# A change to a kernel

A Trainium2 kernel in raw Bass for eight cores. Each change is traced through the code before it is run; then its result is given, and at the end why.

## The inputs

From the reference program:

~~~python
kernel_name = 'mk_seq_postln_d1_jaxref_1024_f1c22a'
~~~

The reference program's inputs, by name, type and shape, before any split over the cores:

~~~text
L0_attn_src: float32 [2, 8192, 1024]
L0_attn_ln1_g: float32 [1024]
L0_attn_ln1_b: float32 [1024]
L0_attn_ln2_g: float32 [1024]
L0_attn_ln2_b: float32 [1024]
L0_attn_W1: float32 [1024, 4096]
L0_attn_b1: float32 [4096]
L0_attn_W2: float32 [4096, 1024]
L0_attn_b2: float32 [1024]
L0_ffn_Wg: float32 [8, 1024]
L0_ffn_bg: float32 [8]
L0_ffn_w1: float32 [8, 2048, 1024]
L0_ffn_w2: float32 [8, 1024, 1024]
~~~

## The kernel

This version passes the check below. Parts that the changes do not touch are left out, as marked.

~~~python
import numpy as np
import ml_dtypes
import concourse.bass as bass
import concourse.mybir as mybir
from concourse.bass_utils import run_bass_kernel_spmd
F32 = mybir.dt.float32
BF16 = mybir.dt.bfloat16
I32 = mybir.dt.int32
U32 = mybir.dt.uint32
AF = mybir.ActivationFunctionType
ALU = mybir.AluOpType
AX = mybir.AxisListType
NCORES = 8
T = 2048
HALO = 256
TH = T + 2 * HALO
D = 1024
DC = 8
H = 16
S = 8192
DFF = 4096
NHC = DFF // 128
NT = T // 128
NKT = TH // 128
NB = NT // 2
NU = NT * 8
E = 8
MDFF = 2048
LN_EPS = 1e-5
CAP = 640
CT = CAP // 128
CH = CAP // 2
CA = 512
NES = 6
LAG = 3
CB = CAP - CA
TA = CA // 128
NSLOT = E * CAP
ROW = 1088
NOS = 5
NXG = 3
HBANK = (4, 5, 0, 1)
BIG = 4096.0
W_CT = 512
W_F = 520
W_S = 528
W_T = 536
PRE = (0, 1, 2, 4, 6)
SBUF_BASE = 16512
SBUF_END = 229376 - 64
class Bump:
    def __init__(self, lo, hi):
        self.at, self.hi = lo, hi
    def take(self, nbytes):
        o = (self.at + 31) // 32 * 32
        self.at = o + nbytes
        assert self.at <= self.hi, (self.at, self.hi)
        return o
class Builder:
# ... lines 60 to 62 left out
        self.te, self.ve, self.se, self.sy, self.ge = nc.tensor, nc.vector, nc.scalar, nc.sync, nc.gpsimd
# ... lines 64 to 79 left out
        self.dve_ffn()
        self.moe()
    def dram(self):
        nc = self.nc
        def ext(name, shape, dt=F32):
            return nc.dram_tensor(name, shape, dt, kind="ExternalInput").ap()
        self.d_srcTB = ext("srcTB", [NKT, 128, DC, 128])
        self.d_srcP = ext("srcP", [TH, D])
        self.d_w1 = ext("w1", [D, DFF])
        self.d_w2 = ext("w2", [DFF, D])
        self.d_b1T = ext("b1T", [128, NHC])
        self.d_rows = ext("rows", [5, D])
        self.d_bg = ext("bg", [1, E])
        self.d_wgT = ext("wgT", [D, E])
        self.d_mw1 = ext("mw1", [E, D, MDFF])
        self.d_mw2 = ext("mw2", [E, D, D])
        self.d_ident = ext("identm", [128, 128], BF16)
# ... lines 97 to 100 left out
        self.d_out = nc.dram_tensor("out", [T, D], F32, kind="ExternalOutput").ap()
        self.d_y = nc.dram_tensor("y_d", [T, D], F32, kind="Internal").ap()
        self.d_acc = nc.dram_tensor("acc_d", [T, D], F32, kind="Internal").ap()
        self.d_pw1 = nc.dram_tensor("pw1_d", [len(PRE), 128, DC, MDFF], BF16, kind="Internal").ap()
        self.d_pw2 = nc.dram_tensor("pw2_d", [len(PRE), 128, DC, D], BF16, kind="Internal").ap()
        self.d_xg = nc.dram_tensor("xg_d", [NSLOT, ROW // 2], I32, kind="Internal").ap()
    def sbuf(self):
        nc = self.nc
        def at(name, shape, dt, off):
            return nc.alloc_sbuf_tensor_at(name, shape, dt, offset=off).ap()
        cb = Bump(SBUF_BASE, SBUF_BASE + 4352)
        def con(name, shape, dt):
            n = int(np.prod(shape[1:])) * (2 if dt == BF16 else 4)
            return at(name, shape, dt, cb.take(n))
        self.IDENT = con("ident_s", [128, 128], BF16)
# ... lines 116 to 124 left out
        self.VONES = con("vones_s", [128, NKT], BF16)
# ... lines 126 to 139 left out
        self.RD = [con(f"rd{k}_s", [128, 6], F32) for k in range(2)]
# ... lines 141 to 160 left out
        RO = W2O + 65536
# ... lines 162 to 167 left out
        self.G1 = at("g1_s", [128, D], F32, g1o)
        self.B1 = at("b1_s", [128, D], F32, b1o)
        self.UBF = at("ubf", [128, D], BF16, nb.take(2048))
        RA = nb.at
        a = Bump(RA, SBUF_END)
        self.SRCB = at("srcb", [128, 7, DC, 128], BF16, a.take(7 * 2048))
        self.VTOK = at("vtok", [128, 7, H, 65], BF16, a.take(7 * 2080))
        self.SF = at("sf", [128, 6, D], F32, a.take(6 * 4096))
        x = Bump(W2O + 49152, W2O + 65536)
        self.ES = at("es", [128, NES, 1280], BF16, x.take(NES * 2560))
        self.TMP = at("tmpa", [128, 2, 384], F32, a.take(2 * 1536))
        self.ONESF = at("onesf_s", [1, 128], F32, a.take(512))
        self.IDENTF = at("identf_s", [128, 128], F32, a.take(512))
        self.UB2 = [self.UBF, at("ubf2", [128, D], BF16, RA)]
        UTO = RA + 7 * 2048 + 7 * 2080 + 4096
# ... lines 183 to 192 left out
        b.at = UTO
# ... lines 194 to 219 left out
        XGR = [at(f"xgs{k}", [128, CT, ROW // 2 - W_CT], I32, r.take(lists)) for k in range(NXG)]
# ... lines 221 to 228 left out
        self.FSG = at("fsg", [128, 512], BF16, f.take(1024))
        self.FO = at("fo", [128, D], F32, f.take(4096))
        self.PS = nc.alloc_psum_tensor("ps", [128, 8, 512], F32).ap()
        self.PSB = self.PS.bitcast(BF16)
    def sems(self):
        sem = self.nc.alloc_semaphore
        self.c_key = [sem(f"c_key{k}") for k in range(7)]
        self.c_row = [sem(f"c_row{k}") for k in range(6)]
        self.c_ident, self.c_const, self.c_ffc, self.c_b2, self.c_g2 = (
            sem("c_" + x) for x in ("ident", "const", "ffc", "b2", "g2"))
        self.c_w1, self.c_w2, self.c_init = sem("c_w1"), sem("c_w2"), sem("c_init")
        self.c_y = [sem(f"c_y{k}") for k in range(3)]
        self.c_u = [sem(f"c_u{k}") for k in range(4)]
        self.p_ub = sem("p_ub")
        self.c_acc = [sem(f"c_acc{k}") for k in range(4)]
        self.c_res = [sem(f"c_res{k}") for k in range(2)]
        self.c_sc = [sem(f"c_sc{k}") for k in range(3)]
        self.c_pw = [sem(f"c_pw{k}") for k in range(len(PRE))]
        self.c_e1 = [sem(f"c_e1{k}") for k in range(2)]
        self.c_e2 = [sem(f"c_e2{k}") for k in range(2)]
        self.c_d1 = [sem(f"c_d1{k}") for k in range(2)]
        self.c_d2 = [sem(f"c_d2{k}") for k in range(2)]
        self.c_xg = [sem(f"c_xg{k}") for k in range(NXG)]
        self.c_za, self.c_xga, self.c_zb, self.c_xgb = (sem("c_" + x) for x in ("za", "xga", "zb", "xgb"))
        self.c_z, self.v_xt = sem("c_z"), sem("v_xt")
        self.c_ga = [sem(f"c_ga{k}") for k in range(8)]
        self.c_gs = [sem(f"c_gs{k}") for k in range(8)]
        self.c_os = [sem(f"c_os{k}") for k in range(NOS)]
        self.v_own = sem("v_own")
        self.t_max, self.v_max = sem("t_max"), sem("v_max")
        self.t_s4, self.t_s, self.s_p, self.v_mask, self.t_pv = (
            sem(x) for x in ("t_s4", "t_s", "s_p", "v_mask", "t_pv"))
        self.v_div, self.v_y, self.p_val = sem("v_div"), sem("v_y"), sem("p_val")
        self.v_var = [sem(f"v_var{k}") for k in range(3)]
        self.p_rs = [sem(f"p_rs{k}") for k in range(3)]
        self.v_u, self.s_ub, self.t_ut, self.s_ut = (sem(x) for x in ("v_u", "s_ub", "t_ut", "s_ut"))
        self.v_hii, self.v_b2, self.p_res = sem("v_hii"), sem("v_b2"), sem("p_res")
        self.t_h, self.s_h, self.t_ff, self.t_q = (sem(x) for x in ("t_h", "s_h", "t_ff", "t_q"))
        self.v_ff, self.v_res, self.v_x = sem("v_ff"), sem("v_res"), sem("v_x")
        self.s_hi, self.v_lo, self.t_hi, self.s_hiT, self.t_gh, self.t_lo, self.s_loT, self.t_g = (
            sem(x) for x in ("s_hi", "v_lo", "t_hi", "s_hiT", "t_gh", "t_lo", "s_loT", "t_g"))
        self.v_df, self.s_ex, self.v_ind, self.t_cnt, self.v_cum, self.v_slot = (
            sem(x) for x in ("v_df", "s_ex", "v_ind", "t_cnt", "v_cum", "v_slot"))
        self.v_flag, self.p_zero = sem("v_flag"), sem("p_zero")
        self.t_gate, self.t_up, self.s_silu, self.v_ab, self.t_o = (
            sem(x) for x in ("t_gate", "t_up", "s_silu", "v_ab", "t_o"))
        self.v_acc, self.v_mvar, self.p_mrs, self.v_out = (sem(x) for x in ("v_acc", "v_mvar", "p_mrs", "v_out"))
    def own(self, ins):
        self.n_own += 1
        ins.then_inc(self.v_own, 1)
        self.ve.wait_ge(self.v_own, self.n_own)
    def preload_set(self, name):
        from concourse.hw_specs import get_activation_tables
        names = list(get_activation_tables(self.nc.m.arch).keys())
        self.se.add_instruction(mybir.InstLoadActFuncSet(
            name=self.nc.get_next_instruction_name(), act_func_set_id=names.index(name),
            ins=[], outs=[]))
    def stats(self, k, src, var_ready):
        ve = self.ve
        ve.bn_stats(self.ST[k][:, 0:6], src[:, 0:512])
        self.own(ve.bn_stats(self.ST[k][:, 6:12], src[:, 512:1024]))
        self.own(ve.bn_aggr(self.MV[k], self.ST[k]))
        ve.tensor_scalar_add(self.VE[k], self.MV[k][:, 1:2], LN_EPS).then_inc(var_ready, 1)
    def rstd(self, k, ready):
        self.ge.tensor_tensor(self.RS[k], self.VE[k], self.MH, ALU.pow).then_inc(ready, 1)
    def sp_attention(self):
        sy = self.sy
        sy.dma_start(out=self.IDENT, in_=self.d_ident).then_inc(self.c_ident, 16)
        sy.dma_start(out=self.VONES, in_=self.d_vones).then_inc(self.c_const, 16)
        sy.dma_start(out=self.TRI, in_=self.d_tri).then_inc(self.c_const, 16)
        for kt in (2, 0):
            sy.wait_ge(self.c_key[kt], 16)
        for kt in range(6):
            self.load_row(kt)
        for kt in (6, 7):
            sy.wait_ge(self.p_val, kt - 5)
            self.load_row(kt)
        for i in range(NT):
            sy.wait_ge(self.v_y, 3 * i + 3)
            sy.dma_start(out=self.d_y[128 * i:128 * i + 128, :],
                         in_=self.SF[:, (i + 2) % 6]).then_inc(self.c_y[i % 3], 16)
            if i == 0:
                for out, in_ in ((self.SUT, self.d_sut), (self.B1T, self.d_b1T), (self.MISC, self.d_misc),
                                 (self.WG, self.d_wgT.rearrange("(c p) e -> p c e", p=128)),
                                 (self.BG, self.d_bg.broadcast_to([128, E])),
                                 (self.G1, self.d_rows[0:1, :].broadcast_to([128, D])),
                                 (self.B1, self.d_rows[1:2, :].broadcast_to([128, D]))):
                    sy.dma_start(out=out, in_=in_).then_inc(self.c_ffc, 16)
            if i + 8 < NKT:
                sy.wait_ge(self.c_y[i % 3], 16 * (i // 3 + 1))
                self.load_row(i + 8)
            if i in (3, 4):
                self.load_u(i - 3)
    def load_row(self, kt):
        self.sy.dma_start(out=self.SF[:, kt % 6],
                          in_=self.d_srcP[128 * kt:128 * kt + 128, :]).then_inc(self.c_row[kt % 6], 16)
    def load_u(self, t):
        sy = self.sy
        sy.wait_ge(self.c_y[t % 3], 16 * (t // 3 + 1))
        sy.dma_start(out=self.U[t % 4], in_=self.d_y[128 * t:128 * t + 128, :]).then_inc(self.c_u[t % 4], 16)
    def pool_attention(self):
        ge = self.ge
        for kt in (2, 0, 1, 3, 4):
            self.load_key(kt)
        ge.wait_ge(self.c_const, 32)
        for kt in range(3):
            self.build_v(kt)
        self.load_key(5)
        for kt in range(3, 5):
            self.build_v(kt)
        self.load_key(6)
        for i in range(NT):
            if i + 5 < NKT:
                if i >= 2:
                    ge.wait_ge(self.t_pv, 8 * (i - 1))
                self.build_v(i + 5)
            if i >= 1 and i + 6 < NKT:
                ge.wait_ge(self.t_s, 8 * i)
                self.load_key(i + 6)
            if i < 12:
                self.load_w(i)
            elif i >= 14:
                self.load_w(i - 2)
            if i == 14:
                for t in (0, 1):
                    ge.wait_ge(self.v_var[0], t + 1)
                    self.rstd(t, self.p_rs[0])
        self.pool_ub()
    def pool_ub(self):
        ge = self.ge
        ge.wait_ge(self.t_s, NU - 8)
        for t in (0, 1):
            ge.wait_ge(self.v_u, t + 1)
            ge.tensor_copy(self.UB2[t], self.U[t]).then_inc(self.p_ub, 1)
    def load_key(self, kt):
        self.ge.dma_start(out=self.SRCB[:, kt % 7], in_=self.d_srcTB[kt]).then_inc(self.c_key[kt % 7], 16)
    def build_v(self, kt):
        ge, sl = self.ge, kt % 7
        ge.wait_ge(self.c_row[kt % 6], 16 * (kt // 6 + 1))
        ge.tensor_copy(self.VTOK[:, sl, :, 64:65], self.VONES[:, kt:kt + 1].unsqueeze(1).broadcast_to([128, H, 1]))
        ge.tensor_copy(self.VTOK[:, sl, :, 0:64],
                       self.SF[:, kt % 6].rearrange("p (h d) -> p h d", h=H)).then_inc(self.p_val, 1)
    def load_w(self, i):
        if i < 8:
            r = self.d_w1.rearrange("(c p) n -> p c n", p=128)
            self.ge.dma_start(out=self.W1[:, i, :], in_=r[:, i, :]).then_inc(self.c_w1, 16)
        else:
            j = 4 * (i - 8)
            r = self.d_w2.rearrange("(c p) n -> p c n", p=128)
            self.ge.dma_start(out=self.W2[:, j:j + 4, :], in_=r[:, j:j + 4, :]).then_inc(self.c_w2, 16)
    def act_attention(self):
        se = self.se
        self.preload_set("exp_and_others")
        se.wait_ge(self.v_max, 4)
        for n in range(NU):
            b0 = 3 * (n % 2)
            se.wait_ge(self.t_s, n + 1)
            if n >= NES:
                se.wait_ge(self.t_pv, n - NES + 1)
            src = bass.AP(self.PS.tensor, self.PS.offset + 512 * b0, [[4096, 128], [896, 2], [1, 640]])
            se.activation(self.ES[:, n % NES, :].rearrange("p (h k) -> p h k", h=2), src, AF.Exp,
                          bias=self.NEGM).then_inc(self.s_p, 1)
        se.wait_ge(self.p_val, NKT)
        for t in (0, 1):
            se.wait_ge(self.t_ut, t + 1)
            se.copy(self.UT[:, :, 128 * t:128 * t + 128],
                    self.PSB[:, t, :].rearrange("p (c n) -> p c n", c=DC)).then_inc(self.s_ut, 1)
    def pe_attention(self):
        te, PS = self.te, self.PS
        for k in range(4):
            te.wait_ge(self.c_key[k], 16)
        te.matmul(PS[:, 0, :], self.SRCB[0:64, 2, 0, :], self.SRCB[0:64, 0:4, 0, :],
                  start=True, stop=True).then_inc(self.t_max, 1)
        te.wait_ge(self.v_max, 2)
        te.matmul(PS[0:1, 1, 0:128], self.MROW, self.IDENTF, is_transpose=True,
                  start=True, stop=True).then_inc(self.t_max, 1)
        te.wait_ge(self.v_max, 3)
        te.matmul(PS[:, 1, 0:1], self.ONESF, self.MROW[0:1, :], start=True, stop=True).then_inc(self.t_max, 1)
        te.wait_ge(self.v_max, 4)
        for n in range(NU + LAG):
            if n < NU:
                self.pe_scores(n)
            if n >= LAG:
                self.pe_values(n - LAG)
            if n - NU in (0, 1):
                t = n - NU
                te.wait_ge(self.s_p, NU - 1)
                te.wait_ge(self.p_ub, t + 1)
                self.pe_turn(t, self.UB2[t], self.t_ut)
    def pe_scores(self, n):
        te, PS = self.te, self.PS
        i, hp = divmod(n, 8)
        b0 = 3 * (n % 2)
        if hp == 0:
            for j in range(5):
                te.wait_ge(self.c_key[(i + j) % 7], 16 * ((i + j) // 7 + 1))
        if n >= 2:
            te.wait_ge(self.s_p, n - 1)
        for x, (j, hf) in enumerate(((4, 0), (1, 1), (0, 0), (2, 1), (1, 0), (3, 1), (2, 0), (4, 1), (3, 0), (0, 1))):
            col = 896 * hf + 128 * j
            if x == 9:
                te.wait_ge(self.t_s4, n + 1)
            mm = te.matmul(PS[:, b0 + col // 512, col % 512:col % 512 + 128],
                           self.SRCB[64 * hf:64 * hf + 64, (i + j) % 7, hp, :],
                           self.SRCB[64 * hf:64 * hf + 64, (i + 2) % 7, hp, :], start=True, stop=True)
            if x == 0:
                mm.then_inc(self.t_s4, 1)
            if x == 9:
                mm.then_inc(self.t_s, 1)
    def pe_values(self, n):
        te, PS = self.te, self.PS
        i, hp = divmod(n, 8)
        g = 3 * i + hp // 3
        if hp == 0:
            te.wait_ge(self.p_val, i + 5)
        if hp % 3 == 0 and g >= 2:
            te.wait_ge(self.v_div, g - 1)
        te.wait_ge(self.v_mask, n + 1)
        for hf in range(2):
            c0 = 65 * (2 * (hp % 3) + hf)
            for j in range(5):
                mm = te.matmul(PS[:, 6 + g % 2, c0:c0 + 65],
                               self.ES[:, n % NES, 640 * hf + 128 * j:640 * hf + 128 * j + 128],
                               self.VTOK[:, (i + j) % 7, 2 * hp + hf, :], start=(j == 0), stop=(j == 4))
        mm.then_inc(self.t_pv, 1)
    def dve_attention(self):
        ve, PS = self.ve, self.PS
        ve.memset(self.ONESF, 1.0)
        ve.memset(self.ONESB, 1.0)
        ve.memset(self.MH, -0.5)
        ve.memzero(self.CZ)
        ve.memset(self.CO, 1.0)
        ve.wait_ge(self.c_ident, 16)
        ve.tensor_copy(self.IDENTF, self.IDENT).then_inc(self.v_max, 1)
        ve.wait_ge(self.t_max, 1)
        ve.tensor_reduce(self.MROW, PS[:, 0, :], AX.X, ALU.max).then_inc(self.v_max, 1)
        ve.wait_ge(self.t_max, 2)
        ve.tensor_reduce(self.MROW[0:1, :], PS[0:1, 1, 0:128], AX.X, ALU.max).then_inc(self.v_max, 1)
        ve.wait_ge(self.t_max, 3)
        ve.tensor_scalar(self.NEGM, PS[:, 1, 0:1], -1.0, 24.0, ALU.mult, ALU.add).then_inc(self.v_max, 1)
        ve.wait_ge(self.c_const, 32)
        for n in range(NU + 4):
            if 1 <= n < NU + 1:
                self.dve_mask(n - 1)
            if n >= 4 and n % 8 in (6, 1, 3):
                self.dve_divide(n - 4)
            if n == NU - 12:
                for t in (0, 1):
                    ve.wait_ge(self.c_u[t], 16)
                    self.stats(t, self.U[t], self.v_var[0])
            if n == NU - 8:
                ve.wait_ge(self.c_ffc, 112)
                self.affine(0)
            if n == NU - 4:
                self.affine(1)
    def dve_mask(self, n):
        tri = self.TRI.unsqueeze(1).broadcast_to([128, 2, 2, 128])
        e = bass.AP(self.ES.tensor, self.ES.offset + (n % NES) * 1280, [[1280 * NES, 128], [640, 2], [512, 2], [1, 128]])
        self.ve.wait_ge(self.s_p, n + 1)
        self.ve.tensor_mul(e, e, tri).then_inc(self.v_mask, 1)
    def dve_divide(self, n):
        ve = self.ve
        i, hp = divmod(n, 8)
        g, h0 = 3 * i + hp // 3, 6 * (hp // 3)
        nh, k = (6 if hp != 7 else 4), (3 * i + hp // 3) % 2
        p = self.PS[:, 6 + k, 0:65 * nh].rearrange("p (h c) -> p h c", c=65)
        ve.wait_ge(self.t_pv, n + 1)
        self.own(ve.reciprocal(self.RD[k][:, 0:nh], p[:, :, 64]))
        tmp = self.TMP[:, k, 0:64 * nh].rearrange("p (h c) -> p h c", c=64)
        ve.tensor_mul(tmp, p[:, :, 0:64],
                      self.RD[k][:, 0:nh].unsqueeze(2).broadcast_to([128, nh, 64])).then_inc(self.v_div, 1)
        ve.wait_ge(self.v_div, g + 1)
        ve.wait_ge(self.c_row[(i + 2) % 6], 16 * ((i + 2) // 6 + 1))
        ve.wait_ge(self.p_val, i + 3)
        y = self.SF[:, (i + 2) % 6, 64 * h0:64 * (h0 + nh)]
        ve.tensor_add(y, y, self.TMP[:, k, 0:64 * nh]).then_inc(self.v_y, 1)
    def affine(self, t):
        ve, k, u = self.ve, t % 2, self.U[t % 4]
        self.own(ve.scalar_tensor_tensor(u, u, self.MV[k][:, 0:1], self.G1, ALU.subtract, ALU.mult))
        ve.wait_ge(self.p_rs[0], t + 1)
        ve.scalar_tensor_tensor(u, u, self.RS[k], self.B1, ALU.mult, ALU.add).then_inc(self.v_u, 1)
    def sp_ffn(self):
        sy = self.sy
        self.attention_done(sy)
        self.rows_stored(sy)
        sy.dma_start(out=self.B2F, in_=self.d_rows[4:5, :].broadcast_to([3, D])).then_inc(self.c_b2, 16)
        for o, r in ((self.G2, 2), (self.B2L, 3)):
            sy.dma_start(out=o, in_=self.d_rows[r:r + 1, :].broadcast_to([128, D])).then_inc(self.c_g2, 16)
        sy.wait_ge(self.t_ut, 2)
        self.load_u(2)
# ... lines 519 to 522 left out
        for b in range(NB):
            if b > 0:
                self.sp_post(2 * b - 1)
                if b + 1 < NB:
                    for t in (2 * b + 2, 2 * b + 3):
# ... lines 528 to 530 left out
                        self.load_u(t)
            if b + 1 == NB:
                self.sp_first()
            self.sp_post(2 * b)
        self.sp_post(NT - 1)
    def attention_done(self, eng):
        eng.wait_ge(self.t_pv, NU)
        eng.wait_ge(self.s_p, NU)
        eng.wait_ge(self.v_y, 3 * NT)
        eng.wait_ge(self.v_u, 2)
    def rows_stored(self, eng):
        for t in range(NT - 3, NT):
            eng.wait_ge(self.c_y[t % 3], 16 * (t // 3 + 1))
    def load_res(self, t):
        self.sy.dma_start(out=self.SB[t % 2], in_=self.d_srcP[HALO + 128 * t:HALO + 128 * t + 128, :]
                          ).then_inc(self.c_res[t % 2], 16)
    def sp_post(self, t):
        sy = self.sy
        sy.wait_ge(self.v_x, t + 1)
        sy.dma_start(out=self.d_acc[128 * t:128 * t + 128, :], in_=self.U[t % 4]).then_inc(self.c_acc[t % 4], 16)
        if t + 2 < NT:
            sy.wait_ge(self.v_res, t + 1)
            self.load_res(t + 2)
    def sp_first(self):
        sy = self.sy
# ... lines 556 to 558 left out
        self.load_xga()
        sy.wait_ge(self.t_h, NB * NHC)
        self.load_za()
        self.sp_w1e(0)
# ... lines 563 to 566 left out
    def pool_ffn(self):
        ge = self.ge
# ... lines 569 to 575 left out
        for b in range(NB):
            if b > 0:
                self.pool_post(2 * b - 1)
                self.scatter(2 * b - 2)
                if b + 1 < NB:
                    self.pool_prep(2 * b + 2)
                self.scatter(2 * b - 1)
                if b + 1 < NB:
                    self.pool_prep(2 * b + 3)
                    for x in range(2):
                        self.precast(n)
                        n += 1
            else:
                self.pool_prep(2)
                self.pool_prep(3)
            if b + 1 == NB:
                self.pool_first()
            self.pool_post(2 * b)
# ... lines 594 to 605 left out
        ge = self.ge
# ... lines 607 to 619 left out
    def gather(self, e, t, rows, last):
        gi = CT * e + t
        self.ge.indirect_dma_start(
            out=self.GA[gi % 8], out_offset=None, in_=rows,
            in_offset=bass.IndirectOffsetOnAxis(ap=self.XG[e][:, t, W_T - W_CT:W_T - W_CT + 1], axis=0),
            bounds_check=last, oob_is_err=False).then_inc(self.c_ga[gi % 8], 16)
    def pool_res(self, t):
        ge = self.ge
        ge.wait_ge(self.c_res[t % 2], 16 * (t // 2 + 1))
        ge.tensor_add(self.SB[t % 2], self.SB[t % 2], self.B2L).then_inc(self.p_res, 1)
    def pool_prep(self, t):
        self.ge.wait_ge(self.v_var[0], t + 1)
        self.rstd(t % 2, self.p_rs[0])
    def pool_post(self, t):
        ge = self.ge
        ge.wait_ge(self.v_var[1], t + 1)
        self.rstd(2 + t % 2, self.p_rs[1])
        ge.wait_ge(self.v_var[2], t + 1)
        self.rstd(2 + t % 2, self.p_rs[2])
        if t + 2 < NT:
            self.pool_res(t + 2)
    def precast(self, n):
        x, part = divmod(n, 6)
        if part < 4:
            lo = 2 * part
            out = self.d_pw1[x][:, lo:lo + 2, :]
            in_ = self.d_mw1[PRE[x]].rearrange("(c p) n -> p c n", p=128)[:, lo:lo + 2, :]
        else:
            lo = 4 * (part - 4)
            out = self.d_pw2[x][:, lo:lo + 4, :]
            in_ = self.d_mw2[PRE[x]].rearrange("(c p) n -> p c n", p=128)[:, lo:lo + 4, :]
        self.ge.dma_start(out=out, in_=in_).then_inc(self.c_pw[x], 16)
    def scatter(self, t):
        ge = self.ge
        ge.wait_ge(self.v_slot, t + 1)
        ge.wait_ge(self.s_hi, t + 1)
        ge.wait_ge(self.c_init, 16)
        for a in range(2):
            ge.indirect_dma_start(
                out=self.d_xg, out_offset=bass.IndirectOffsetOnAxis(ap=self.SI[t % 3][:, a:a + 1], axis=0),
                in_=self.HII[t % 3], in_offset=None, bounds_check=self.r_slot, oob_is_err=False
            ).then_inc(self.c_sc[t % 3], 16)
    def act_ffn(self):
        se = self.se
# ... lines 664 to 701 left out
    def act_cast(self, t):
        se = self.se
        se.wait_ge(self.v_u, t + 1)
        se.wait_ge(self.t_ut, t)
        se.copy(self.UBF, self.U[t % 4]).then_inc(self.s_ub, 1)
    def act_ut(self, t):
        se, c = self.se, 128 * (t % 2)
        se.wait_ge(self.t_ut, t + 1)
        se.copy(self.UT[:, :, c:c + 128],
                self.PSB[:, 3, :].rearrange("p (c n) -> p c n", c=DC)).then_inc(self.s_ut, 1)
    def act_hi(self, t):
        se = self.se
        se.wait_ge(self.v_x, t + 1)
        if t >= 3:
            se.wait_ge(self.c_sc[t % 3], 32 * (t // 3))
        if t % 3 == 1:
            se.wait_ge(self.c_init, 16)
        se.copy(self.HI[t % 3][:, 0:D], self.U[t % 4]).then_inc(self.s_hi, 1)
    def act_hiT(self, t):
        se = self.se
        se.wait_ge(self.t_hi, t + 1)
        if t > 0:
            se.wait_ge(self.t_g, t)
        se.copy(self.HT, self.PSB[:, 3, :].rearrange("p (c n) -> p c n", c=DC)).then_inc(self.s_hiT, 1)
    def act_loT(self, t):
        se = self.se
        se.wait_ge(self.t_lo, t + 1)
        se.wait_ge(self.t_gh, t + 1)
        se.copy(self.HT, self.PSB[:, 3, :].rearrange("p (c n) -> p c n", c=DC)).then_inc(self.s_loT, 1)
    def act_gate(self, t):
        self.se.wait_ge(self.v_df, t + 1)
        self.se.activation(self.G["ex"], self.G["df"], AF.Tanh, scale=0.5).then_inc(self.s_ex, 1)
# ... lines 734 to 749 left out
    def act_silu_a(self, j):
        se = self.se
        se.wait_ge(self.t_gate, j + 1)
        if j >= 2:
            se.wait_ge(self.v_ab, j - 1)
        se.activation(self.SG[j % 2][:, 0:CA], self.PS[:, j % 2, :], AF.Silu).then_inc(self.s_silu, 1)
    def pe_ffn(self):
        te, PS = self.te, self.PS
# ... lines 758 to 817 left out
    def pe_turn(self, bank, src, done):
        for dc in range(DC):
            mm = self.te.matmul(self.PSB[:, bank, 128 * dc:128 * dc + 128], src[:, 128 * dc:128 * dc + 128], self.IDENT,
                                is_transpose=True, start=True, stop=True)
        mm.then_inc(done, 1)
    def pe_hi(self, t):
        te = self.te
        te.wait_ge(self.s_hi, t + 1)
        if t > 0:
            te.wait_ge(self.s_loT, t)
        if t + 2 < NT:
            te.wait_ge(self.s_ut, min(t // 2 * 2 + 4, NT))
        self.pe_turn(3, self.HI[t % 3], self.t_hi)
    def pe_lo(self, t):
        te = self.te
        te.wait_ge(self.s_hiT, t + 1)
        if t > 0:
            te.wait_ge(self.v_cum, t)
        for dc in range(DC):
            mm = te.matmul(self.PS[:, 2, 0:16], self.HT[:, dc, :], self.WGC[:, dc, :], start=(dc == 0), stop=False)
        mm.then_inc(self.t_gh, 1)
        te.wait_ge(self.v_lo, t + 1)
        self.pe_turn(3, self.LO, self.t_lo)
    def pe_gate(self, t):
        te = self.te
        te.wait_ge(self.s_loT, t + 1)
        for dc in range(DC):
            mm = te.matmul(self.PS[:, 2, 0:8], self.HT[:, dc, :], self.WGC[:, dc, 0:8], start=False,
                           stop=(dc == DC - 1))
        mm.then_inc(self.t_g, 1)
    def pe_count(self, t):
        te = self.te
        te.wait_ge(self.v_ind, t + 1)
        te.matmul(self.PS[:, 2, 16:24], self.SUT, self.G["ind"], start=True, stop=True)
        te.matmul(self.PS[:, 2, 24:32], self.ONESB, self.G["ind"], start=False, stop=True,
                  skip_group_check=True).then_inc(self.t_cnt, 1)
    def pe_first(self):
        te, PS = self.te, self.PS
        pa, pb = NT - 2, NT - 1
        self.wait_w1(0)
        te.wait_ge(self.v_xt, TA)
        te.wait_ge(self.s_h, NB * NHC)
        te.wait_ge(self.v_ff, pa + 1)
        for j in range(DC):
# ... lines 862 to 894 left out
    def pe_rows(self, e, t, bank, n0):
        te = self.te
        for f in range(DC):
            te.wait_ge(self.v_ab, n0 + f + 1)
            for hf in range(2):
                mm = te.matmul(self.PS[:, bank + hf, :], self.AB[:, f, 128 * t:128 * t + 128],
                               self.W2E[e % 2][:, f, 512 * hf:512 * hf + 512], start=(f == 0), stop=(f == DC - 1))
        mm.then_inc(self.t_o, 1)
    def dve_ffn(self):
        ve = self.ve
# ... lines 905 to 949 left out
    def dve_prep(self, t):
        self.ve.wait_ge(self.c_u[t % 4], 16 * (t // 4 + 1))
        self.stats(t % 2, self.U[t % 4], self.v_var[0])
        self.affine(t)
    def dve_post(self, t):
        ve = self.ve
# ... lines 956 to 990 left out
    def dve_ab_a(self, j):
        ve = self.ve
        ve.wait_ge(self.s_silu, j + 1)
        ve.wait_ge(self.t_up, j + 1)
        ve.tensor_mul(self.AB[:, j, 0:CA], self.SG[j % 2][:, 0:CA], self.PS[:, 4 + j % 2, :]).then_inc(self.v_ab, 1)
    def dve_lo(self, t):
        ve = self.ve
        ve.wait_ge(self.s_hi, t + 1)
        if t > 0:
            ve.wait_ge(self.t_lo, t)
        ve.tensor_sub(self.LO, self.U[t % 4], self.HI[t % 3][:, 0:D]).then_inc(self.v_lo, 1)
    def dve_turn(self, out, z, m):
        self.ve.transpose(
            out[:, :, 128 * m:128 * m + 128].rearrange("p j (g b) -> p g j b", b=32),
            z[:, 4 * m:4 * m + 4, :].rearrange("p g (j b) -> p g j b", b=32)).then_inc(self.v_xt, 1)
    def dve_gate(self, t):
        ve, g, PS = self.ve, self.G, self.PS
# ... lines 1008 to 1017 left out
        ve.tensor_tensor(g["mm"][:, 0:1], g["ixf"][:, 0:1], g["ixf"][:, 1:2], ALU.min)
        self.own(ve.tensor_tensor(g["mm"][:, 1:2], g["ixf"][:, 0:1], g["ixf"][:, 1:2], ALU.max))
# ... lines 1020 to 1026 left out
        else:
            ve.wait_ge(self.v_hii, 1 if t % 3 == 0 else 4)
        ve.tensor_scalar(hii[:, W_F:W_F + 16].rearrange("p (a e) -> p a e", a=2), g["ohm"],
                         self.MISC[:, 32 + t:33 + t], BIG, ALU.mult, ALU.add)
# ... lines 1031 to 1038 left out
        ve, g, PS = self.ve, self.G, self.PS
        ve.wait_ge(self.t_cnt, t + 1)
        self.own(ve.tensor_add(g["sl"], PS[:, 2, 16:24], self.BASEC))
# ... lines 1042 to 1050 left out
    def moe(self):
        nc, ve, g = self.nc, self.ve, self.G
        ve.wait_ge(self.v_cum, NT)
        ve.wait_ge(self.v_slot, NT)
        self.own(ve.tensor_sub(g["sl"], self.BASEC, self.MISC[:, 24:32]))
        self.own(ve.tensor_tensor(g["sl"][:, 0:1], g["sl"][:, 0:1], self.CNTA, ALU.max))
        self.own(ve.tensor_reduce(g["df"], g["sl"], AX.X, ALU.max))
        ve.tensor_scalar(self.FLAG, g["df"], float(CAP), None, ALU.is_gt).then_inc(self.v_flag, 1)
        for eng in (self.te, ve, self.se, self.sy, self.ge):
            eng.wait_ge(self.v_flag, 1)
        over = nc.values_load(self.FLAG[0:1, 0:1], min_val=0, max_val=1,
                              skip_runtime_bounds_check_because="written as 0 or 1 by is_gt")
# ... lines 1063 to 1071 left out
        with nc.Else():
# ... lines 1073 to 1076 left out
            self.dve_experts()
    def ffn_done(self, eng):
        eng.wait_ge(self.t_ff, NT)
        eng.wait_ge(self.v_cum, NT)
        eng.wait_ge(self.s_loT, NT)
        for k in range(3):
            eng.wait_ge(self.c_sc[k], 32 * len(range(k, NT, 3)))
        for k in range(4):
            eng.wait_ge(self.c_acc[k], 4 * NT)
    def rows_scattered(self, eng):
        for k in range(3):
            eng.wait_ge(self.c_sc[k], 32 * len(range(k, NT, 3)))
    def acc_stored(self, eng):
        for k in range(4):
            eng.wait_ge(self.c_acc[k], 4 * NT)
    def sp_w1e(self, e):
        x = PRE.index(e)
        self.sy.wait_ge(self.c_pw[x], 96)
        self.sy.dma_start(out=self.W1E[e % 2], in_=self.d_pw1[x]).then_inc(self.c_e1[e % 2], 16)
    def sp_w1e_part(self, e, lo, hi):
        x = PRE.index(e)
        self.sy.wait_ge(self.c_pw[x], 96)
        self.sy.dma_start(out=self.W1E[e % 2][:, lo:hi, :], in_=self.d_pw1[x][:, lo:hi, :]
                          ).then_inc(self.c_e1[e % 2], 16)
    def sp_w2e(self, e):
        self.sy.dma_start(out=self.W2E[e % 2], in_=self.d_pw2[PRE.index(e)]).then_inc(self.c_e2[e % 2], 16)
    def sp_experts(self):
        sy = self.sy
# ... lines 1105 to 1127 left out
    def load_xga(self):
        self.sy.dma_start(
            out=self.XG0[:, 0:TA, :], in_=self.d_xg[0:CA, W_CT:].rearrange("(t p) c -> p t c", p=128)
        ).then_inc(self.c_xga, 16)
    def load_za(self):
        for q in range(4):
            self.sy.dma_start(
                out=self.Z0A[32 * q:32 * q + 32],
                in_=self.d_xg.bitcast(BF16)[0:CA, 256 * q:256 * q + 256].rearrange("(g b) x -> b g x", b=32)
            ).then_inc(self.c_za, 16)
    def load_zb(self):
        for q in range(4):
            self.sy.dma_start(
                out=self.Z0B[32 * q:32 * q + 32],
                in_=self.d_xg.bitcast(BF16)[CA:CAP, 256 * q:256 * q + 256].rearrange("(g b) x -> b g x", b=32)
            ).then_inc(self.c_zb, 16)
    def load_z(self, e):
        for q in range(4):
            self.sy.dma_start(
                out=self.Z[32 * q:32 * q + 32],
                in_=self.d_xg.bitcast(BF16)[CAP * e:CAP * e + CAP, 256 * q:256 * q + 256]
                .rearrange("(g b) x -> b g x", b=32)).then_inc(self.c_z, 16)
    def load_xgb(self):
        self.sy.dma_start(
            out=self.XG0[:, TA:CT, :], in_=self.d_xg[CA:CAP, W_CT:].rearrange("(t p) c -> p t c", p=128)
        ).then_inc(self.c_xgb, 16)
    def load_xg(self, e):
        self.sy.dma_start(
            out=self.XG[e], in_=self.d_xg[CAP * e:CAP * e + CAP, W_CT:].rearrange("(t p) c -> p t c", p=128)
        ).then_inc(self.c_xg[e % NXG], 16)
    def pool_experts(self):
        ge = self.ge
# ... lines 1160 to 1204 left out
    def pool_out(self, gi):
        ge, (e, t) = self.ge, divmod(gi, CT)
        ge.wait_ge(self.v_out, gi + 1)
        ge.indirect_dma_start(
            out=self.d_out,
            out_offset=bass.IndirectOffsetOnAxis(ap=self.XG[e][:, t, W_S - W_CT + e:W_S - W_CT + e + 1], axis=0),
            in_=self.OS[gi % NOS], in_offset=None, bounds_check=self.r_tok, oob_is_err=False
        ).then_inc(self.c_os[gi % NOS], 16)
    def pe_experts(self):
        te, PS = self.te, self.PS
# ... lines 1215 to 1278 left out
    def wait_w1(self, e):
        if e == 1:
            self.te.wait_ge(self.c_e1[1], 32)
        elif e in PRE:
            self.te.wait_ge(self.c_e1[e % 2], 16 * len([x for x in PRE if x <= e and x % 2 == e % 2]))
        else:
            self.te.wait_ge(self.c_d1[e % 2], 64 * len([x for x in range(e + 1) if x not in PRE and x % 2 == e % 2]))
    def wait_w2(self, e):
        if e in PRE:
            self.te.wait_ge(self.c_e2[e % 2], 16 * len([x for x in PRE if x <= e and x % 2 == e % 2]))
        else:
            self.te.wait_ge(self.c_d2[e % 2], 16 * len([x for x in range(e + 1) if x not in PRE and x % 2 == e % 2]))
    def act_experts(self):
        se = self.se
# ... lines 1293 to 1309 left out
        ve, PS = self.ve, self.PS
# ... lines 1311 to 1365 left out
    def dve_rows(self, e, t, bank):
        ve, gi = self.ve, CT * e + t
        ga = self.GA[gi % 8]
        ve.wait_ge(self.t_o, gi + 1)
        ve.wait_ge(self.c_ga[gi % 8], 16 * (gi // 8 + 1))
        ve.scalar_tensor_tensor(
            ga, self.PS[:, bank:bank + 2, :].rearrange("p b n -> p (b n)"),
            self.XG[e].bitcast(F32)[:, t, e:e + 1], ga, ALU.mult, ALU.add).then_inc(self.v_acc, 1)
    def dve_stats(self, gi):
        self.ve.wait_ge(self.v_acc, gi + 1)
        self.stats(gi % 4, self.GA[gi % 8], self.v_mvar)
    def dve_out(self, gi):
        ve, q = self.ve, gi % 4
        ve.wait_ge(self.p_mrs, gi + 1)
        if gi >= NOS:
            ve.wait_ge(self.c_os[gi % NOS], 16 * (gi // NOS))
        ve.tensor_scalar(self.OS[gi % NOS], self.GA[gi % 8], self.MV[q][:, 0:1], self.RS[q],
                         ALU.subtract, ALU.mult).then_inc(self.v_out, 1)
    def sem_dense(self):
        sem = self.nc.alloc_semaphore
        self.f_ld, self.f_st = sem("f_ld"), sem("f_st")
        self.f_tx, self.f_sx, self.f_th, self.f_ss, self.f_va, self.f_to, self.f_vy = (
            sem(x) for x in ("f_tx", "f_sx", "f_th", "f_ss", "f_va", "f_to", "f_vy"))
        self.f_var, self.f_rs, self.f_vo = sem("f_var"), sem("f_rs"), sem("f_vo")
    def pool_dense(self):
        ge = self.ge
# ... lines 1392 to 1434 left out
        te, PS = self.te, self.PS
# ... lines 1436 to 1469 left out
    def act_dense(self):
        se = self.se
        self.ffn_done(se)
        for c in range(4):
            for t in range(4):
                se.wait_ge(self.f_tx, 4 * c + t + 1)
                se.copy(self.FXT[:, :, 128 * t:128 * t + 128],
                        self.PSB[:, 0, :].rearrange("p (c n) -> p c n", c=DC)).then_inc(self.f_sx, 1)
            for e in range(E):
                for j in range(DC):
# ... lines 1480 to 1485 left out
        ve, PS = self.ve, self.PS
# ... lines 1487 to 1510 left out
    def sp_dense(self):
        sy = self.sy
        self.ffn_done(sy)
        for n in range(16):
            sy.wait_ge(self.f_vo, n + 1)
            sy.dma_start(out=self.d_out[128 * n:128 * n + 128, :], in_=self.FO).then_inc(self.f_st, 16)
        sy.wait_ge(self.f_st, 256)
_NC_CACHE = {}
def get_nc():
    if "nc" not in _NC_CACHE:
        _NC_CACHE["nc"] = Builder().nc
    return _NC_CACHE["nc"]
def make_inputs(core, X):
    bf = ml_dtypes.bfloat16
    b, t0 = core // 4, 2048 * (core % 4)
    src = np.asarray(X["L0_attn_src"][b], np.float32)
    pad = np.zeros((TH, D), np.float32)
    lo, hi = max(0, t0 - HALO), min(S, t0 + T + HALO)
    pad[lo - (t0 - HALO):hi - (t0 - HALO)] = src[lo:hi]
    srcTB = np.ascontiguousarray(pad.reshape(NKT, 128, DC, 128).transpose(0, 3, 2, 1))
    inside = (np.arange(TH) + t0 - HALO >= 0) & (np.arange(TH) + t0 - HALO < S)
    vones = inside.reshape(NKT, 128).T.astype(np.float32).astype(bf)
    k = np.arange(128)[:, None]
    q = np.arange(128)[None, :]
    tri = np.stack([(k >= q), (k <= q)], axis=1).astype(np.float32).astype(bf)
    misc = np.zeros((128, 48), np.float32)
    misc[:, 0:16] = np.tile(np.arange(8), 2)[None, :]
    misc[0:3, 16:19] = np.eye(3)
    misc[:, 24:32] = (np.arange(8) * CAP)[None, :]
    misc[:, 32:48] = np.arange(16)[None, :] * 128 + np.arange(128)[:, None] - BIG
    f = lambda n: np.asarray(X[n], np.float32)
    return {
        "srcTB": srcTB,
        "srcP": pad,
        "w1": np.ascontiguousarray(f("L0_attn_W1")),
        "w2": np.ascontiguousarray(f("L0_attn_W2")),
        "b1T": np.ascontiguousarray(f("L0_attn_b1").reshape(NHC, 128).T),
        "rows": np.stack([f("L0_attn_ln1_g"), f("L0_attn_ln1_b"), f("L0_attn_ln2_g"), f("L0_attn_ln2_b"),
                          f("L0_attn_b2")]),
        "bg": f("L0_ffn_bg").reshape(1, E),
        "wgT": np.ascontiguousarray(f("L0_ffn_Wg").T),
        "mw1": np.ascontiguousarray(f("L0_ffn_w1").transpose(0, 2, 1).reshape(E, 4, DC, 32, MDFF)
# ... lines 1553 to 1560 left out
def kernel(**inputs):
    nc = get_nc()
    in_maps = [make_inputs(c, inputs) for c in range(NCORES)]
    res = run_bass_kernel_spmd(nc, in_maps, core_ids=list(range(NCORES)))
    out = np.empty((2, S, D), np.float32)
    for c in range(NCORES):
        b, t0 = c // 4, 2048 * (c % 4)
        out[b, t0:t0 + T] = np.asarray(res.results[c]["out"])
    return out
~~~

## The check

Each version is built for the chip and then run in the instruction-level simulator with its race detector on. The run must end, and the outputs must be finite and agree with the reference within bounds. A version can fail by a data race, a semaphore race, a deadlock, NaN or inf, wrong values, a read of memory that it has not written, or a refusal by the build. The simulator fills memory that was never written with NaN and refuses most reads of bytes that still belong to an earlier tile.

## Change 1, to the kernel above

~~~diff
--- before.py
+++ after.py
@@ -24,6 +24,7 @@
 NKT = TH // 128
 NB = NT // 2
 NU = NT * 8
+NKEY = 8 * (NKT - 5)
 E = 8
 MDFF = 2048
 LN_EPS = 1e-5
@@ -83,7 +84,6 @@
         nc = self.nc
         def ext(name, shape, dt=F32):
             return nc.dram_tensor(name, shape, dt, kind="ExternalInput").ap()
-        self.d_srcTB = ext("srcTB", [NKT, 128, DC, 128])
         self.d_srcP = ext("srcP", [TH, D])
         self.d_w1 = ext("w1", [D, DFF])
         self.d_w2 = ext("w2", [DFF, D])
@@ -171,7 +171,7 @@
         RA = nb.at
         a = Bump(RA, SBUF_END)
         self.SRCB = at("srcb", [128, 7, DC, 128], BF16, a.take(7 * 2048))
-        self.VTOK = at("vtok", [128, 7, H, 65], BF16, a.take(7 * 2080))
+        self.VTOK = at("vtok", [128, 7, DC, 130], BF16, a.take(7 * 2080))
         self.SF = at("sf", [128, 6, D], F32, a.take(6 * 4096))
         x = Bump(W2O + 49152, W2O + 65536)
         self.ES = at("es", [128, NES, 1280], BF16, x.take(NES * 2560))
@@ -232,7 +232,8 @@
         self.PSB = self.PS.bitcast(BF16)
     def sems(self):
         sem = self.nc.alloc_semaphore
-        self.c_key = [sem(f"c_key{k}") for k in range(7)]
+        self.t_k0, self.s_k0, self.v_k0, self.t_kt, self.v_kt = (
+            sem(x) for x in ("t_k0", "s_k0", "v_k0", "t_kt", "v_kt"))
         self.c_row = [sem(f"c_row{k}") for k in range(6)]
         self.c_ident, self.c_const, self.c_ffc, self.c_b2, self.c_g2 = (
             sem("c_" + x) for x in ("ident", "const", "ffc", "b2", "g2"))
@@ -296,8 +297,6 @@
         sy.dma_start(out=self.IDENT, in_=self.d_ident).then_inc(self.c_ident, 16)
         sy.dma_start(out=self.VONES, in_=self.d_vones).then_inc(self.c_const, 16)
         sy.dma_start(out=self.TRI, in_=self.d_tri).then_inc(self.c_const, 16)
-        for kt in (2, 0):
-            sy.wait_ge(self.c_key[kt], 16)
         for kt in range(6):
             self.load_row(kt)
         for kt in (6, 7):
@@ -328,23 +327,14 @@
         sy.dma_start(out=self.U[t % 4], in_=self.d_y[128 * t:128 * t + 128, :]).then_inc(self.c_u[t % 4], 16)
     def pool_attention(self):
         ge = self.ge
-        for kt in (2, 0, 1, 3, 4):
-            self.load_key(kt)
         ge.wait_ge(self.c_const, 32)
-        for kt in range(3):
+        for kt in range(6):
             self.build_v(kt)
-        self.load_key(5)
-        for kt in range(3, 5):
-            self.build_v(kt)
-        self.load_key(6)
         for i in range(NT):
-            if i + 5 < NKT:
-                if i >= 2:
-                    ge.wait_ge(self.t_pv, 8 * (i - 1))
-                self.build_v(i + 5)
-            if i >= 1 and i + 6 < NKT:
-                ge.wait_ge(self.t_s, 8 * i)
-                self.load_key(i + 6)
+            if i + 6 < NKT:
+                if i >= 1:
+                    ge.wait_ge(self.t_pv, 8 * i)
+                self.build_v(i + 6)
             if i < 12:
                 self.load_w(i)
             elif i >= 14:
@@ -360,14 +350,13 @@
         for t in (0, 1):
             ge.wait_ge(self.v_u, t + 1)
             ge.tensor_copy(self.UB2[t], self.U[t]).then_inc(self.p_ub, 1)
-    def load_key(self, kt):
-        self.ge.dma_start(out=self.SRCB[:, kt % 7], in_=self.d_srcTB[kt]).then_inc(self.c_key[kt % 7], 16)
     def build_v(self, kt):
         ge, sl = self.ge, kt % 7
         ge.wait_ge(self.c_row[kt % 6], 16 * (kt // 6 + 1))
-        ge.tensor_copy(self.VTOK[:, sl, :, 64:65], self.VONES[:, kt:kt + 1].unsqueeze(1).broadcast_to([128, H, 1]))
-        ge.tensor_copy(self.VTOK[:, sl, :, 0:64],
-                       self.SF[:, kt % 6].rearrange("p (h d) -> p h d", h=H)).then_inc(self.p_val, 1)
+        ge.tensor_copy(self.VTOK[:, sl, :, 0:130:129],
+                       self.VONES[:, kt:kt + 1].unsqueeze(1).broadcast_to([128, DC, 2]))
+        ge.tensor_copy(self.VTOK[:, sl, :, 1:129],
+                       self.SF[:, kt % 6].rearrange("p (c n) -> p c n", c=DC)).then_inc(self.p_val, 1)
     def load_w(self, i):
         if i < 8:
             r = self.d_w1.rearrange("(c p) n -> p c n", p=128)
@@ -379,6 +368,9 @@
     def act_attention(self):
         se = self.se
         self.preload_set("exp_and_others")
+        for kt in (0, 2, 4):
+            se.wait_ge(self.t_k0, kt + 1)
+            se.copy(self.SRCB[:, kt], self.PSB[:, 2 + kt, :].rearrange("p (c n) -> p c n", c=DC)).then_inc(self.s_k0, 1)
         se.wait_ge(self.v_max, 4)
         for n in range(NU):
             b0 = 3 * (n % 2)
@@ -395,8 +387,15 @@
                     self.PSB[:, t, :].rearrange("p (c n) -> p c n", c=DC)).then_inc(self.s_ut, 1)
     def pe_attention(self):
         te, PS = self.te, self.PS
-        for k in range(4):
-            te.wait_ge(self.c_key[k], 16)
+        te.wait_ge(self.c_ident, 16)
+        for kt in range(5):
+            te.wait_ge(self.p_val, kt + 1)
+            for hp in range(DC):
+                mm = te.matmul(self.PSB[:, 2 + kt, 128 * hp:128 * hp + 128], self.VTOK[:, kt, hp, 1:129],
+                               self.IDENT, is_transpose=True, start=True, stop=True)
+            mm.then_inc(self.t_k0, 1)
+        te.wait_ge(self.s_k0, 2)
+        te.wait_ge(self.v_k0, 2)
         te.matmul(PS[:, 0, :], self.SRCB[0:64, 2, 0, :], self.SRCB[0:64, 0:4, 0, :],
                   start=True, stop=True).then_inc(self.t_max, 1)
         te.wait_ge(self.v_max, 2)
@@ -419,11 +418,17 @@
         te, PS = self.te, self.PS
         i, hp = divmod(n, 8)
         b0 = 3 * (n % 2)
-        if hp == 0:
-            for j in range(5):
-                te.wait_ge(self.c_key[(i + j) % 7], 16 * ((i + j) // 7 + 1))
+        if n == 0:
+            te.wait_ge(self.s_k0, 3)
         if n >= 2:
             te.wait_ge(self.s_p, n - 1)
+            te.wait_ge(self.v_kt, min(n - 1, NKEY))
+        if n < NKEY:
+            kt = i + 5
+            if hp == 0:
+                te.wait_ge(self.p_val, kt + 1)
+            te.matmul(self.PSB[:, b0 + 1, 256:384], self.VTOK[:, kt % 7, hp, 1:129], self.IDENT,
+                      is_transpose=True, start=True, stop=True).then_inc(self.t_kt, 1)
         for x, (j, hf) in enumerate(((4, 0), (1, 1), (0, 0), (2, 1), (1, 0), (3, 1), (2, 0), (4, 1), (3, 0), (0, 1))):
             col = 896 * hf + 128 * j
             if x == 9:
@@ -449,7 +454,7 @@
             for j in range(5):
                 mm = te.matmul(PS[:, 6 + g % 2, c0:c0 + 65],
                                self.ES[:, n % NES, 640 * hf + 128 * j:640 * hf + 128 * j + 128],
-                               self.VTOK[:, (i + j) % 7, 2 * hp + hf, :], start=(j == 0), stop=(j == 4))
+                               self.VTOK[:, (i + j) % 7, hp, 65 * hf:65 * hf + 65], start=(j == 0), stop=(j == 4))
         mm.then_inc(self.t_pv, 1)
     def dve_attention(self):
         ve, PS = self.ve, self.PS
@@ -460,6 +465,10 @@
         ve.memset(self.CO, 1.0)
         ve.wait_ge(self.c_ident, 16)
         ve.tensor_copy(self.IDENTF, self.IDENT).then_inc(self.v_max, 1)
+        for kt in (1, 3):
+            ve.wait_ge(self.t_k0, kt + 1)
+            ve.tensor_copy(self.SRCB[:, kt], self.PSB[:, 2 + kt, :].rearrange("p (c n) -> p c n", c=DC)
+                           ).then_inc(self.v_k0, 1)
         ve.wait_ge(self.t_max, 1)
         ve.tensor_reduce(self.MROW, PS[:, 0, :], AX.X, ALU.max).then_inc(self.v_max, 1)
         ve.wait_ge(self.t_max, 2)
@@ -468,6 +477,8 @@
         ve.tensor_scalar(self.NEGM, PS[:, 1, 0:1], -1.0, 24.0, ALU.mult, ALU.add).then_inc(self.v_max, 1)
         ve.wait_ge(self.c_const, 32)
         for n in range(NU + 4):
+            if n < NKEY:
+                self.dve_key(n)
             if 1 <= n < NU + 1:
                 self.dve_mask(n - 1)
             if n >= 4 and n % 8 in (6, 1, 3):
@@ -481,6 +492,11 @@
                 self.affine(0)
             if n == NU - 4:
                 self.affine(1)
+    def dve_key(self, n):
+        i, hp = divmod(n, 8)
+        self.ve.wait_ge(self.t_kt, n + 1)
+        self.ve.tensor_copy(self.SRCB[:, (i + 5) % 7, hp, :], self.PSB[:, 3 * (n % 2) + 1, 256:384]
+                            ).then_inc(self.v_kt, 1)
     def dve_mask(self, n):
         tri = self.TRI.unsqueeze(1).broadcast_to([128, 2, 2, 128])
         e = bass.AP(self.ES.tensor, self.ES.offset + (n % NES) * 1280, [[1280 * NES, 128], [640, 2], [512, 2], [1, 128]])
@@ -491,12 +507,13 @@
         i, hp = divmod(n, 8)
         g, h0 = 3 * i + hp // 3, 6 * (hp // 3)
         nh, k = (6 if hp != 7 else 4), (3 * i + hp // 3) % 2
-        p = self.PS[:, 6 + k, 0:65 * nh].rearrange("p (h c) -> p h c", c=65)
+        p = self.PS[:, 6 + k, 0:65 * nh].rearrange("p (h c) -> p h c", c=130)
+        rd = self.RD[k][:, 0:nh].rearrange("p (h a) -> p h a", a=2)
         ve.wait_ge(self.t_pv, n + 1)
-        self.own(ve.reciprocal(self.RD[k][:, 0:nh], p[:, :, 64]))
-        tmp = self.TMP[:, k, 0:64 * nh].rearrange("p (h c) -> p h c", c=64)
-        ve.tensor_mul(tmp, p[:, :, 0:64],
-                      self.RD[k][:, 0:nh].unsqueeze(2).broadcast_to([128, nh, 64])).then_inc(self.v_div, 1)
+        self.own(ve.reciprocal(rd, p[:, :, 0:130:129]))
+        tmp = self.TMP[:, k, 0:64 * nh].rearrange("p (h a d) -> p h a d", a=2, d=64)
+        ve.tensor_mul(tmp, p[:, :, 1:129].rearrange("p h (a d) -> p h a d", a=2),
+                      rd.unsqueeze(3).broadcast_to([128, nh // 2, 2, 64])).then_inc(self.v_div, 1)
         ve.wait_ge(self.v_div, g + 1)
         ve.wait_ge(self.c_row[(i + 2) % 6], 16 * ((i + 2) // 6 + 1))
         ve.wait_ge(self.p_val, i + 3)
@@ -582,6 +599,9 @@
                 self.scatter(2 * b - 1)
                 if b + 1 < NB:
                     self.pool_prep(2 * b + 3)
+                self.pool_res(2 * b)
+                self.pool_res(2 * b + 1)
+                if b + 1 < NB:
                     for x in range(2):
                         self.precast(n)
                         n += 1
@@ -636,8 +656,6 @@
         self.rstd(2 + t % 2, self.p_rs[1])
         ge.wait_ge(self.v_var[2], t + 1)
         self.rstd(2 + t % 2, self.p_rs[2])
-        if t + 2 < NT:
-            self.pool_res(t + 2)
     def precast(self, n):
         x, part = divmod(n, 6)
         if part < 4:
@@ -1527,7 +1545,6 @@
     pad = np.zeros((TH, D), np.float32)
     lo, hi = max(0, t0 - HALO), min(S, t0 + T + HALO)
     pad[lo - (t0 - HALO):hi - (t0 - HALO)] = src[lo:hi]
-    srcTB = np.ascontiguousarray(pad.reshape(NKT, 128, DC, 128).transpose(0, 3, 2, 1))
     inside = (np.arange(TH) + t0 - HALO >= 0) & (np.arange(TH) + t0 - HALO < S)
     vones = inside.reshape(NKT, 128).T.astype(np.float32).astype(bf)
     k = np.arange(128)[:, None]
@@ -1540,7 +1557,6 @@
     misc[:, 32:48] = np.arange(16)[None, :] * 128 + np.arange(128)[:, None] - BIG
     f = lambda n: np.asarray(X[n], np.float32)
     return {
-        "srcTB": srcTB,
         "srcP": pad,
         "w1": np.ascontiguousarray(f("L0_attn_W1")),
         "w2": np.ascontiguousarray(f("L0_attn_W2")),
~~~

### Trace

1. The diff, in order.
- NKEY = 8*(20-5) = 120.
- `srcTB` leaves the DRAM inputs and `make_inputs`.
- VTOK goes from [128,7,16,65] to [128,7,8,130].
- The `c_key` semaphores go; `t_k0, s_k0, v_k0, t_kt, v_kt` arrive.
- SP loses its two key waits.
- Pool loses `load_key`, builds six V slots first, then `build_v(i + 6)` under `t_pv >= 8*i`.
- `build_v` writes ones at columns 0 and 129 and values at 1:129.
- ACT copies PSUM banks 2, 4, 6 into SRCB slots 0, 2, 4; DVE copies banks 3, 5 into slots 1, 3.
- PE transposes five slots at the start and one chunk per unit into bank `b0 + 1`.
- `pe_values` and `dve_divide` take the new layout.
- `dve_key` copies each chunk to SRCB.
- `pool_res` moves from `pool_post` into the block loop of `pool_ffn`.

2. VTOK size and layout. Old: 16*65 = 1040 elements per slot; new: 8*130 = 1040. The space is unchanged. For hf=0, columns 0:65 are one, then head 2hp. For hf=1, columns 65:130 are head 2hp+1, then one. Does the divide still find the denominators? With six heads, p is [128,3,130] and `p[:, :, 0:130:129]` takes columns 0 and 129 of each pair, which hold the two sums. `p[:, :, 1:129]` split as (a d) gives the two heads in order. With nh=4 it is two pairs. Every shape agrees, and TMP keeps its head order.

3. Key contents. `srcTB` held token-transposed chunks: partition d, chunk c, token. The transpose of `VTOK[:, kt, hp, 1:129]` gives partition d, column token, for chunk hp. Both come from the same padded rows, the second through `srcP` and the Pool cast. The slice starts one element in, a 2-byte address, which the Trainium skill's SBUF page allows for bf16. The PSUM output is bf16 and unit step over 128 elements, beginning at byte 512 of the bank in the per-unit transposes and at byte 256*hp in the startup ones, so every transpose pair is an aligned word.

4. Startup. `te.wait_ge(self.p_val, kt + 1)` precedes transpose kt, which fills bank 2+kt (2 to 6), one bank per slot. ACT waits `t_k0` 1, 3, 5; DVE waits 2, 4. No reader shares a bank with a later startup transpose. Could the max matmul read an unwritten slot? It reads slots 0 to 3, and `s_k0 >= 2` plus `v_k0 >= 2` cover 0, 2 and 1, 3. Unit 0 waits `s_k0 >= 3` for slot 4. Scores of unit 1 write banks 3 to 5, whose readers finished under those same waits.

5. VTOK reuse. In loop i Pool builds key i+6 into slot (i-1)%7 after `t_pv >= 8*i`. The value matmuls of tile i-1 are then finished, and that slot's transposes came much earlier on PE. At i=1: slot 0, t_pv 8. At i=13: key 19, slot 5, t_pv 104; slot 5 held key 12, last used by tile 12, whose units end at 104. Closed.

6. Startup or steady deadlock? PE at n=8i needs p_val i+6, built in Pool loop i-1 under t_pv 8(i-1). By then `pe_values` has run through unit 8i-4, so t_pv can reach 8i-3. For i=1 the needed build 6 is loop 0, with no t_pv wait, and row 6 is loaded after p_val 1. Row i+5 is loaded after output i-3 is stored, long before. `dve_key(n)` waits only for the transpose of n, which needs s_p n-1 and v_kt n-1. No cycle appears.

7. SRCB order. At n=8i+hp, `dve_key` writes slot (i+5)%7, which last held key i-2. PE finished the scores of tile i-2 before this transpose, since matmuls complete in program order. Does tile i+1 read key i+5 too early? For hp=0 at n=8i+8 the wait is v_kt >= 8i+7, while chunk 0 needs 8i+1. Chunk 7 at n=8i+15 needs 8i+8 and waits 8i+14. For the last keys n-1 is capped at 120. The same v_kt wait also protects the transpose's own columns from overwriting by unit n+2.

8. Columns of bank `b0 + 1`. The bf16 range 256:384 is bytes 512 to 767, or fp32 columns 128 to 191. Scores use `col = 896 * hf + 128 * j`: (4,0) is 512, that is bank b0+1 columns 0 to 127; (0,1) is 896, that is bank b0+1 columns 384 to 511. The chunk lies in the gap, so bytes do not overlap. A second transpose or a score with start=True clears only written-bits; nothing accumulates there.

9. Do accesses to that bank by DVE and PE stay apart in time? Run n=0. PE writes the transpose into bank 1, partitions 0 to 127, and increments `t_kt` to 1. The next PE instruction is x=0, (4,0), col 512, writing bank 1 columns 0 to 127. There is no wait between the two; `t_s4` guards only x=9. DVE meanwhile passes `self.ve.wait_ge(self.t_kt, n + 1)` and runs its `tensor_copy` from `PSB[:, 3 * (n % 2) + 1, 256:384]`, also bank 1, all partitions. Nothing makes x=0 wait for `v_kt` 1.

10. Could a later wait order them? x=9, (0,1), also writes bank 1 and waits only on `t_s4 >= 1`, which x=0 itself raises. The first v_kt wait is at n=2, `v_kt >= 1`, after both writes. At n=1 the picture repeats in bank 4; at n=64, in bank 1; at n=119, in bank 4. ACT's Exp of n waits for t_s but not v_kt, so ACT may also read the bank beside DVE's copy. The Trainium skill's PSUM page says TensorE writing and VectorE reading one bank and quadrant at once raise a collision even at disjoint columns, and tells kernels to guard by bank and quadrant. This pair has no guard.

11. `pool_res` move. Before, t=0..13 gave results 2 to 15; now b=1..7 gives 2b, 2b+1, again 2 to 15, in the same order, so p_res counts agree. `load_res(2b+1)` follows v_x and v_res of tile 2b-1, and `scatter(2b-1)` already needs s_hi 2b. How DVE interleaves its prep and post lies in left-out lines.

12. Weighing: the layout, key values, slot reuse and counts hold. The unguarded bank sharing between `dve_key(n)` and the score matmuls of the same unit starts at unit 0 and recurs in each of 120 units, with a plausible overlap right after the transpose. The expected first failure is a PSUM bank conflict; the remaining doubt is whether the detector counts disjoint columns of a bank.

Verdict before the run: it fails with a data race (chance of passing: 24 in 100).

### Result

The version failed with a data race.

~~~text
PsumBankConflict: PSUM bank conflict (core 0): DVE READ(ps) and the earlier PE WRITE(ps) both use PSUM bank 1, partitions 0-31, and nothing orders them: the earlier instruction is PE instruction #45 and engine DVE is only synchronized with PE instructions through #44.
Prior Instruction I-795 :  PE Matmult out=[dt.float32@ps_set+512:[[4096, 128], [1, 128]]] in=[dt.bfloat16@srcb_108_set+2048:[[7168, 64], [1, 128]], dt.bfloat16@srcb_108_set+4096:[[7168, 64], [1, 128]]] start_tensor_calc=True stop_tensor_calc=True tile_size=(64, 128) tile_position=(0, 0)  update:S[t_s4]++1
Current Instruction I-4097 : DVE TensorCopy out=[dt.bfloat16@srcb_108_set+5120:[[7168, 128], [1, 128]]] in=[dt.bfloat16@ps_set+1280:[[8192, 128], [1, 128]]]  update:S[v_kt]++1
~~~

## Trying a fix

Step 9 found it: PE #45 is unit 0's (4,0) score, writing bank 1 at column 0; DVE's `dve_key(0)` reads byte 512 there, knowing only transpose #44 through `t_kt`. A `v_kt` wait after the transpose also separates (0,1) and Exp, in every key unit.

~~~diff
--- before.py
+++ after.py
@@ -430,4 +430,5 @@
             te.matmul(self.PSB[:, b0 + 1, 256:384], self.VTOK[:, kt % 7, hp, 1:129], self.IDENT,
                       is_transpose=True, start=True, stop=True).then_inc(self.t_kt, 1)
+            te.wait_ge(self.v_kt, n + 1)
         for x, (j, hf) in enumerate(((4, 0), (1, 1), (0, 0), (2, 1), (1, 0), (3, 1), (2, 0), (4, 1), (3, 0), (0, 1))):
             col = 896 * hf + 128 * j
~~~

Both scores in bank `b0 + 1` now follow the DVE copy, and Exp follows them through `t_s`. The copy of unit n needs earlier DVE work only up to mask n-2 and divide n-5, whose PE parts are already issued, so no cycle appears. The `v_kt` total stays 120. The remaining risk is a second fault, likely in the moved `pool_res` calls, whose DVE order is left out. Chance of passing: 80 in 100.

The patched version passed the check.

The pass bears out the missing `v_kt` order and clears the forecast's worry about `pool_res`, a guess at left-out lines; the patched version was not run on a chip. The patch cures the fault. It also holds the eight scores outside bank `b0 + 1`, giving up their overlap with the key copy. "only up to mask n-2 and divide n-5" is false for units 117 to 119: the `stats` calls at `n == NU - 12` come first too.

## Why change 1 failed

The rule comes from the Trainium skill's PSUM page and the message: order engines by bank and quadrant, not by address. Before the change keys came by DMA into `SRCB`, so DVE read no score bank during the unit loop. The page measures TensorE-write against VectorE-read collisions on a chip at disjoint columns, with wrong data, so a run on a chip could go wrong too; this kernel was not run on one.

The trace in hindsight. The forecast was right; steps 9 and 10 decided it. The result settles step 12's doubt: the detector does count disjoint columns of one bank. Step 10's further pairs, x=9 against DVE and Exp on ACT against DVE, were not reported; the patched version orders both. Step 11 left the DVE order open, since its lines are left out; the patched version keeps the `pool_res` move and passes.

To carry over. When a change tucks a transpose into spare columns of a PSUM bank, list every access that an engine other than the reader makes to that bank in a quadrant the read touches, and check that each is ordered before or after the read; disjoint columns do not order them.
